# A change to a kernel

A Trainium2 kernel in raw Bass. Each change is traced through the code before it is run; then its result is given, and at the end why.

## The inputs

From the reference program:

~~~python
kernel_name = 'mk_cond_seq_d2_seqx_r4_8fc394'
~~~

The reference program's inputs, by name, type and shape:

~~~text
x: float32 [64, 64, 256]
cond_1024: float32 [64, 256]
mask_BxS_bf0: bool [64, 64]
L0_cond_w_adaln1: float32 [512, 256]
L0_cond_b_adaln1: float32 [512]
L0_cond_w_adaln2: float32 [512, 256]
L0_cond_b_adaln2: float32 [512]
L0_cond_wq: float32 [256, 256]
L0_cond_bq: float32 [256]
L0_cond_wk: float32 [256, 256]
L0_cond_bk: float32 [256]
L0_cond_wv: float32 [256, 256]
L0_cond_bv: float32 [256]
L0_cond_wo: float32 [256, 256]
L0_cond_bo: float32 [256]
L0_cond_w1: float32 [1024, 256]
L0_cond_b1: float32 [1024]
L0_cond_w2: float32 [256, 1024]
L0_cond_b2: float32 [256]
L1_cond_Wc: float32 [256, 1536]
L1_cond_bc: float32 [1536]
L1_cond_Wq: float32 [256, 256]
L1_cond_bq: float32 [256]
L1_cond_Wk: float32 [256, 256]
L1_cond_bk: float32 [256]
L1_cond_Wv: float32 [256, 256]
L1_cond_bv: float32 [256]
L1_cond_Wo: float32 [256, 256]
L1_cond_bo: float32 [256]
L1_cond_W1: float32 [256, 1024]
L1_cond_b1: float32 [1024]
L1_cond_W2: float32 [1024, 256]
L1_cond_b2: float32 [256]
~~~

## The kernel

This version passes the check below. Parts that the changes do not touch are left out, as marked.

~~~python
from contextlib import ExitStack
import numpy as np
import concourse.bass as bass
from concourse import mybir
from concourse.alu_op_type import AluOpType as ALU
ACT = mybir.ActivationFunctionType
AX = mybir.AxisListType
F32 = mybir.dt.float32
F32R = mybir.dt.float32r
U8 = mybir.dt.uint8
P = 128
B, S, H = 64, 64, 256
NH = 16
HD = H // NH
MLP = 1024
EPS = 1e-5
GB = 4
G = GB * S
T = G // P
C = H // P
NG = B // GB
HC = MLP // P
HP = HC // 2
ROUNDS = NG // 2 - 1
HT = 4
RT = 2
PAIR = 2 * (HD + 1)
NPAIR = NH // 2
# ... lines 29 to 37 left out
COLS, NCOLS = {}, 0
# ... lines 39 to 43 left out
class Unit:
    def __init__(self, r, c):
        self.static = isinstance(r, int)
        self.index = 4 * r + c
        self.layer = c % 4 // 2
        self.stream = c % 2
        self.turn = r + c // 4
        self.group = 2 * r + 2 * (c // 4) + c % 2
def build(nc, x, cond_t, mask, pieces, cols, rows, ident_in, out):
    ctx = ExitStack()
    with ctx:
        def sb(name, shape, dt=F32):
            return ctx.enter_context(nc.sbuf_tensor(name, shape, dt))
# ... lines 57 to 63 left out
        wvo = [[sb(f"wvo{l}{h}", [P, C, 2 * H], F32R) for h in ("hi", "lo")] for l in range(2)]
        w1 = [[sb(f"w1{l}{h}", [P, 2, C, MLP // 2], F32R) for h in ("hi", "lo")] for l in range(2)]
        w2 = [[sb(f"w2{l}{h}", [P, HC, H], F32R) for h in ("hi", "lo")] for l in range(2)]
        ring = sb("ring", [P, RING, PIECE])
        ident = sb("ident", [P, P])
        col = sb("col", [P, NCOLS])
        row = sb("row", [P, len(ROWS), H])
        mask8 = sb("mask8", [P, NG * T, S], U8)
# ... lines 72 to 77 stand in the diff
        xres = [sb(f"xres{s}", [P, T, H]) for s in "AB"]
        xout = sb("xout", [P, T, H])
        gate_rows = xout[0:B, :, :]
        part = [sb(f"part{w}", [P, T, H]) for w in range(2)]
        gate = [sb(f"gate{w}", [P, T, H]) for w in range(2)]
# ... lines 83 to 87 left out
        mod = [sb(f"mod{w}", [P, C, G]) for w in range(2)]
        nrm = [[sb(f"nrm{w}{h}", [P, C, G], F32R) for h in ("hi", "lo")] for w in range(2)]
        maskf = sb("maskf", [P, T, S])
        qt = sb("qt", [P, C, G])
        kt = sb("kt", [P, C, G])
        kheads = sb("kheads", [P, C, HT, G])
        vt = sb("vt", [P, T, H])
        vswap = sb("vswap", [P, T, H])
        vpairs = sb("vpairs", [P, GB, NPAIR, PAIR])
        prob = sb("prob", [P, T, RT, C * HT, S])
        top = sb("top", [P, T, RT, C * HT])
        probt = sb("probt", [P, T, RT, 4, P])
        inv = sb("inv", [P, T, NH])
        yn = sb("yn", [P, T, H])
        yt = [sb(f"yt{h}", [P, C, G], F32R) for h in ("hi", "lo")]
        hid = sb("hid", [P, 2, 2, G])
        ht = [sb(f"ht{h}", [P, HC, G], F32R) for h in ("hi", "lo")]
# ... lines 105 to 123 stand in the diff
                eng.wait_ge(s[name], per * (u.index - back) + k)
        def await_group(eng, name, u, back=0, per=1, k=1):
            if not u.static or u.group >= back:
                eng.wait_ge(s[name], per * (u.group - back) + k)
        def await_alone(eng, name, u, back=0, per=1, k=1):
            if not u.static or u.index >= back:
                eng.wait_ge(s[name], per * (u.index - back) + k)
# ... lines 131 to 149 stand in the diff
            return ap.bitcast(F32)
        def split_parts(name):
            kind, l = name[:2], int(name[2])
            if kind == "qk":
                return [w[:, :, :].rearrange("p c n -> p (c n)") for w in wqk[l]]
            if kind == "vo":
                return [w[:, :, :].rearrange("p c n -> p (c n)") for w in wvo[l]]
            part_no = "ab".index(name[3])
# ... lines 158 to 161 left out
        def await_piece(eng, name):
            n = PIECES.index(name)
            eng.wait_ge(s[f"piece_in{n % RING}"], 16 * (n // RING) + 16)
        def staged(name):
            return ring[:, PIECES.index(name) % RING, :]
        def run_slots(eng, slot):
# ... lines 168 to 170 left out
            with eng.Fori(1, ROUNDS) as i:
                for q in range(1, 5):
                    slot(Unit(i, q), Unit(i, q - 1), Unit(i, q + 1))
            for q in range(1, 4):
                slot(Unit(ROUNDS, q), Unit(ROUNDS, q - 1), Unit(ROUNDS, q + 1) if q < 3 else None)
            slot(None, Unit(ROUNDS, 3), None)
        block = ctx.enter_context(nc.Block())
        @block.sync
        def _(sp):
# ... lines 180 to 186 stand in the diff
                for half in range(2):
                    sp.dma_start(gate[w][64 * half:64 * half + 64, :, :],
                                 gates_g[u.group, w, half].partition_broadcast(64)).then_inc(s[f"gate_in{w}"], 16)
            def load_piece(n):
                if n >= RING:
                    old = PIECES[n - RING]
                    if old in ADAPTIVE:
                        sp.wait_ge(s["ada_mm"], ADAPTIVE.index(old) + 1)
                    else:
                        sp.wait_ge(s["w_hi"], SPLIT.index(old) + 1)
                        sp.wait_ge(s["w_lo"], SPLIT.index(old) + 1)
                sp.dma_start(ring[:, n % RING, :], pieces[n]).then_inc(s[f"piece_in{n % RING}"], 16)
            load_x(Unit(0, 0))
            sp.dma_start(ident[:, :], ident_in).then_inc(s["const_in"], 16)
            sp.dma_start(cond[:, :, :], cond_t.rearrange("(c p) b -> p c b", p=P)).then_inc(s["const_in"], 16)
            sp.dma_start(col[:, :], cols).then_inc(s["const_in"], 16)
            load_piece(0)
            load_piece(1)
            sp.dma_start(row[:, :, :], rows.partition_broadcast(P)).then_inc(s["const_in"], 16)
# ... lines 206 to 212 left out
            sp.wait_ge(s["ada_read"], ADA_READS)
            sp.dma_start(gates_dram.rearrange("w b f -> b w f"), gate_rows[:, :, :]).then_inc(s["gate_out"], 16)
            sp.wait_ge(s["gate_out"], 16)
            def swap_values(u):
                await_unit(sp, "v_done", u)
                await_unit(sp, "vpairs_done", u, back=1, per=4, k=4)
                for half in range(2):
                    sp.dma_start(vswap[64 * half:64 * half + 64, :, :], vt[64 - 64 * half:128 - 64 * half, :, :])\
                      .then_inc(s["v_swapped"], 16)
            def slot(a, m, nx):
                if a is not None:
                    swap_values(a)
                if m is not None and m.layer == 1:
                    load_gate(1, m)
# ... lines 227 to 233 stand in the diff
                    if q in (2, 3):
                        load_x(Unit(i, q + 2))
                    slot(Unit(i, q), Unit(i, q - 1), Unit(i, q + 1))
            slot(Unit(0, 0), None, Unit(0, 1))
            round_(0)
            with sp.Fori(1, ROUNDS) as i:
# ... lines 240 to 243 left out
            sp.wait_ge(s["out_stored"], 16 * NG)
        @block.tensor
        def _(pe):
            def product(o, n_k, lhs, rhs, moving=False, lo_wait=None):
                for k in range(n_k):
                    for weight in range(2):
                        pair = (weight, 0) if moving else (0, weight)
                        pe.matmul(o, lhs(k, pair[0]), rhs(k, pair[1]), start=(k == 0 and weight == 0), stop=False)
                if lo_wait is not None:
                    lo_wait()
# ... lines 254 to 259 stand in the diff
                    for c in range(C):
                        mm = pe.transpose(bk[:, c * G + t * P:c * G + (t + 1) * P],
                                          src[:, t, c * P:(c + 1) * P], ident[:, :])
                return mm
            def turn_norm0(u):
                await_unit(pe, "xn0", u, per=T, k=T)
                turn(xn[0], b_turn).then_inc(s["turned0"], 1)
            def adaptive(name):
                n = ADAPTIVE.index(name)
                await_piece(pe, name)
                if n:
                    pe.wait_ge(s["ada_read"], sum(READS[:n]))
# ... lines 272 to 275 left out
                for j in FEATURE_CHUNKS[name]:
                    for k in range(C):
                        mm = pe.matmul(b_mlp[:, j * B:(j + 1) * B], w[:, k, j * P:(j + 1) * P], cc[:, k, :],
                                       start=(k == 0), stop=(k == C - 1))
                if name in GATE_COLUMNS:
                    a = GATE_COLUMNS[name]
                    for k in range(C):
                        mm = pe.matmul(b_mlp[0:B, 256:512], cc[:, k, :], w[:, k, a:a + H],
                                       start=(k == 0), stop=(k == C - 1))
                mm.then_inc(s["ada_mm"], 1)
            def project(u):
                w, x_ = wqk[u.layer], nrm[0]
                await_unit(pe, "hi0", u)
                for which, name, free in ((1, "k_mm", "pt_dve"), (0, "q_mm", "pt_act")):
                    await_unit(pe, free, u, back=1, per=T, k=1)
                    for c in range(C):
                        a = which * H + c * P
                        mm = product(b_mix[which][:, c * G:(c + 1) * G], C, lambda k, h: w[h][:, k, a:a + P],
                                     lambda k, h: x_[h][:, k, :], moving=True,
                                     lo_wait=lambda: which == 1 and c == 0 and await_unit(pe, "lo0", u))
# ... lines 296 to 321 stand in the diff
            def hidden(u, a):
# ... lines 323 to 358 stand in the diff
                    mm.then_inc(s["pt_mm"], 1)
            def values(u, t):
                for r in range(RT):
                    if t == 0 and r == 0:
                        await_alone(pe, "vpairs_done", u, per=4, k=4)
                    await_alone(pe, ("pt_act", "pt_dve")[r], u, per=T, k=t + 1)
                    for q in range(4):
                        pair = 4 * (q // 2) + 2 * r + q % 2
                        for j in range(2):
                            mm = pe.matmul(b_y[t][64 * j:64 * j + 64, pair * PAIR:(pair + 1) * PAIR],
                                           probt[:, t, r, q, 64 * j:64 * j + 64], vpairs[:, 2 * t + j, pair, :],
                                           start=True, stop=True)
                mm.then_inc(s["pv_mm"], 1)
            def turn_y(u):
                await_unit(pe, "y_done", u, per=T, k=T)
# ... lines 374 to 384 stand in the diff
            def slot(a, m, nx):
                first = m is None
                if a is not None:
# ... lines 388 to 398 stand in the diff
                if first:
                    for name in ADAPTIVE[1:]:
                        adaptive(name)
                if a is not None:
                    turn_probs(a, m, 0)
# ... lines 404 to 416 stand in the diff
            run_slots(pe, slot)
        @block.scalar
        def _(act):
            def split_hi(name):
# ... lines 421 to 427 stand in the diff
                    await_unit(act, "v_mm", u, back=1)
                act.activation(nrm[w][0][:, :, :], mod[w][:, :, :], ACT.Copy).then_inc(s[f"hi{w}"], 1)
            act.wait_ge(s["const_in"], 16 * CONSTS)
            act.activation(silu_cond[:, :, :], cond[:, :, :], ACT.Silu).then_inc(s["silu"], 1)
            for name in PIECES[:EARLY]:
                if name in SPLIT:
                    split_hi(name)
            norm_hi(0, Unit(0, 0))
            def slot(a, m, nx):
                if a is not None:
                    for name, dst in (("k", kt), ("q", qt)):
                        await_unit(act, f"{name}_mm", a)
                        if name == "q":
                            await_unit(act, "score_mm", a, back=1, per=4, k=4)
                        else:
                            await_unit(act, "kheads_done", a, back=1, per=HT, k=HT)
                        for c in range(C):
                            act.activation(dst[:, c, :], b_mix["qk".index(name)][:, c * G:(c + 1) * G], ACT.Identity,
                                           bias=c_(f"b{name}{a.layer}", c)).then_inc(s[f"{name}_done"], 1)
                if m is not None:
                    norm_hi(1, m)
# ... lines 449 to 461 stand in the diff
                    for name in PIECES[EARLY:]:
                        if name in SPLIT:
                            split_hi(name)
                if a is not None:
                    for t in range(T):
                        for r in range(RT):
                            await_unit(act, "shifted", a, per=4, k=2 * t + r + 1)
                            act.activation(prob[:, t, r], prob[:, t, r], ACT.Exp, scale=SCORE_SCALE[a.layer])\
                               .then_inc(s["exp_done"], 1)
                    for t in range(T):
                        await_unit(act, "pt_mm", a, per=4, k=2 * t + 1)
                        await_unit(act, "pv_mm", a, back=1, per=T, k=T)
                        act.activation(probt[:, t, 0], b_pt[t][0][:, :].rearrange("p (q n) -> p q n", q=4), ACT.Copy)\
                           .then_inc(s["pt_act"], 1)
                    await_unit(act, "y_turned", a)
                    await_unit(act, "wo_mm", a, back=1)
# ... lines 478 to 483 stand in the diff
            def split_lo(name):
                dve.wait_ge(s["w_hi"], SPLIT.index(name) + 1)
                hi, lo = split_parts(name)
                dve.tensor_tensor(lo, staged(name), raw(hi), ALU.subtract).then_inc(s["w_lo"], 1)
            def adaptive(name):
                n = ADAPTIVE.index(name)
                dve.wait_ge(s["ada_mm"], n + 1)
                for j, (dst, chunk, plus) in FEATURE_TARGETS(name, scale, shift).items():
                    dve.tensor_scalar(dst[:, chunk, :], b_mlp[:, j * B:(j + 1) * B], c_(name, j), plus,
                                      ALU.add, ALU.add).then_inc(s["ada_read"], 1)
                if name in GATE_COLUMNS:
# ... lines 495 to 503 stand in the diff
                await_unit(dve, f"aggr{w}", u, per=T, k=T)
                dve.tensor_scalar(var_eps[w][:, :], moments[w][:, :, 1], EPS, None, ALU.add).then_inc(s[f"var{w}"], 1)
            def normed(w, u, src):
                await_unit(dve, f"rstd{w}", u)
                await_unit(dve, f"turned{w}", u, back=1)
                for t in range(T):
                    dve.tensor_scalar(xn[w][:, t, :], src[:, t, :], moments[w][:, t, 0:1], rstd[w][:, t:t + 1],
# ... lines 511 to 542 stand in the diff
                else:
                    await_unit(dve, "v_done", u)
                    await_unit(dve, "pv_mm", u, back=1, per=T, k=T)
                for odd in range(2):
                    half = slice(64 * odd, 64 * odd + 64)
# ... lines 548 to 555 stand in the diff
                    await_unit(dve, "score_mm", u, per=4, k=k)
                    await_unit(dve, "pt_mm", u, back=1, per=4, k=4)
                    if u.layer == 0:
                        dve.tensor_tensor(dst, src, maskf[:, t, :].unsqueeze(1).broadcast_to([P, C * HT, S]),
                                          ALU.add).then_inc(s["masked"], 1)
                        await_group(dve, "masked", u, per=4, k=k)
                        src = dst
                    dve.tensor_reduce(top[:, t, r, :], src, AX.X, ALU.max).then_inc(s["topped"], 1)
                    await_unit(dve, "topped", u, per=4, k=k)
                    dve.tensor_tensor(dst, src, top[:, t, r, :].unsqueeze(2).broadcast_to([P, C * HT, S]),
                                      ALU.subtract).then_inc(s["shifted"], 1)
            dve.memset(vpairs[:, :, :, :], 0.0).then_inc(s["dve_ready"], 1)
            dve.wait_ge(s["dve_ready"], 1)
            dve.memset(vpairs[0:64, :, :, HD:HD + 1], 1.0).then_inc(s["dve_ready"], 1)
            dve.memset(vpairs[64:128, :, :, PAIR - 1:PAIR], 1.0).then_inc(s["dve_ready"], 1)
# ... lines 571 to 584 stand in the diff
                    await_unit(dve, "score_mm", a, back=1, per=4, k=4)
# ... lines 586 to 611 stand in the diff
                            split_lo(name)
# ... lines 613 to 713 stand in the diff
ADA_READS = sum(READS)
CONSTS = 6
def FEATURE_TARGETS(name, scale, shift):
    one, none = (scale, 1.0), (shift, 0.0)
    parts = {"ada1": {0: (one, 0, 0), 2: (none, 0, 0)}, "ada2": {0: (one, 0, 1), 2: (none, 0, 1)},
             "c0": {0: (none, 1, 0), 2: (one, 1, 0)}, "c1": {2: (none, 1, 1)}, "c2": {0: (one, 1, 1)}}[name]
    return {j + c: (kind[0][l][w], c, kind[1]) for j, (kind, l, w) in parts.items() for c in range(C)}
# ... lines 721 to 759 left out
~~~

## The check

Each version is built for the chip and then run in the instruction-level simulator with its race detector on. The run must end, and the outputs must be finite and agree with the reference within bounds. A version can fail by a data race, a semaphore race, a deadlock, NaN or inf, wrong values, a read of memory that it has not written, or a refusal by the build. The simulator fills memory that was never written with NaN and refuses most reads of bytes that still belong to an earlier tile. The race detector takes semaphore waits and drains, with what follows from them, as order. Queue order serves between TensorE's matmuls and transposes, except in the row-tile case below; on another engine it does not order a compute instruction's write after an earlier compute instruction's read, whatever the distance. It also counts as data races, when nothing orders them, two engines on one PSUM bank and 32-partition quadrant, reads included; two matmuls from different row tiles of one tiling mode into one bank and quadrant; and two Pool instructions in which different Q7 cores both read or both write the same 16 partitions, the cores being counted from each operand's start partition. A wait on an engine's compute instruction covers its earlier compute instructions. Most reads of SBUF or PSUM bytes last written under another tensor's name are refused, padding included.

## Change 1, to the kernel above

~~~diff
--- before.py
+++ after.py
@@ -72,6 +72,7 @@
         cond = sb("cond", [P, C, B])
         silu_cond = sb("silu_cond", [P, C, B])
         minus_half = sb("minus_half", [P, T])
+        table_probe = sb("table_probe", [P, 1])
         scale = [[sb(f"scale{l}{w}", [P, C, B]) for w in range(2)] for l in range(2)]
         shift = [[sb(f"shift{l}{w}", [P, C, B]) for w in range(2)] for l in range(2)]
         xin = [sb(f"xin{s}", [P, T, H]) for s in "AB"]
@@ -105,19 +106,21 @@
         b_turn = bank("b_turn")
         b_mix = [bank("b_mix0"), bank("b_mix1")]
         b_score = [[bank(f"b_score{t}{r}") for r in range(RT)] for t in range(T)]
+        b_hid = b_mix + [b_turn, b_mix[0]]
         b_y = [b_score[t][0] for t in range(T)]
         b_wo = b_score[0][1]
         b_yt = b_score[1][1]
+        b_v = b_score[1][1]
         b_pt = [b_mix, [b_score[1][1], b_score[0][1]]]
         b_mlp = bank("b_mlp")
         names = """const_in xin_A xin_B gate_in0 gate_in1 gate_out out_stored piece_in0 piece_in1 piece_in2
             w_hi w_lo ada_mm ada_read pool_ready dve_ready silu
-            stat0 aggr0 var0 rstd0 xn0 turned0 scaled0 mod0 hi0 lo0
-            stat1 aggr1 var1 rstd1 xn1 turned1 scaled1 mod1 hi1 lo1
+            stat0 aggr0 var0 rstd0 xn0 turned0 mod0 hi0 lo0
+            stat1 aggr1 var1 rstd1 xn1 turned1 mod1 hi1 lo1 gelu_table
             q_mm k_mm v_mm q_done k_done kheads_done v_done v_swapped vpairs_done score_mm mask_ready masked topped shifted exp_done
             pt_mm pt_act pt_dve pv_mm inv_done y_done y_turned y_hi y_lo wo_mm
-            w1_mm h_f32 h_hi h_lo w2_mm
-            base0 sum0 gated0 res0 base1 sum1 gated1 res1""".split()
+            w1_mm h_f32 h_hi h_lo_pool h_lo_dve w2_mm
+            gate_bias0 base0 gated0 res0 gate_bias1 base1 gated1 res1""".split()
         s = {n: ctx.enter_context(nc.semaphore(f"s_{n}")) for n in names}
         def await_unit(eng, name, u, back=0, per=1, k=1):
             if not u.static or u.index >= back:
@@ -131,19 +134,12 @@
                 eng.nop(nofuse=True)
         def await_x(eng, u):
             eng.wait_ge(s["xin_" + "AB"[u.stream]], 16 * u.turn + 16)
-        def await_residual(eng, w, u):
-            if u.layer == 0:
-                await_unit(eng, f"sum{w}", u)
-            else:
-                await_group(eng, f"res{w}", u)
         def c_(name, j):
             return col[:, COLS[name][0] + j:COLS[name][0] + j + 1]
         def row_all(name):
             return row[:, ROWS.index(name), :].unsqueeze(1).broadcast_to([P, T, H])
-        def tokens(m, u):
-            return m[:, :, bass.ds(u.group * GB, GB)].unsqueeze(3).broadcast_to([P, C, GB, S])
-        def by_seq(ap):
-            return ap.rearrange("p c (b s) -> p c b s", b=GB)
+        def of_seq(m, u, c, b):
+            return m[:, c, bass.ds(u.group * GB + b, 1)]
         def by_chunk(bk):
             return bk[:, :].rearrange("p (c n) -> p c n", c=2)
         def raw(ap):
@@ -180,7 +176,8 @@
             def load_x(u):
                 if not u.static or u.turn >= 1:
                     sp.wait_ge(s["xn0"], T * (u.index - 4) + T)
-                    sp.wait_ge(s["base0"], u.group - 2 + 1)
+                    sp.wait_ge(s["base0"], u.index - 4 + 1)
+                    sp.nop(nofuse=True)
                 sp.dma_start(xin[u.stream][:, :, :], x_g[u.group]).then_inc(s["xin_" + "AB"[u.stream]], 16)
             def load_gate(w, u):
                 await_group(sp, f"gated{w}", u, back=1)
@@ -227,7 +224,7 @@
                 if a is not None and a.layer == 1:
                     load_gate(0, a)
                 if m is not None and m.layer == 1:
-                    await_group(sp, "res1", m)
+                    await_alone(sp, "res1", m)
                     sp.dma_start(out_g[m.group], xout[:, :, :]).then_inc(s["out_stored"], 16)
             def round_(i):
                 for q in range(1, 5):
@@ -254,6 +251,19 @@
                 for k in range(n_k):
                     mm = pe.matmul(o, lhs(k, 0 if moving else 1), rhs(k, 1 if moving else 0), start=False,
                                    stop=(k == n_k - 1))
+                return mm
+            def out_products(bk, n_k, x_, w, cols_, hi_wait, lo_wait):
+                for t in range(T):
+                    for k in range(n_k):
+                        hi_wait(t, k)
+                        for weight in range(2):
+                            pe.matmul(bk[:, t * H:(t + 1) * H], x_[0][:, k, t * P:(t + 1) * P], w[weight][:, k, cols_],
+                                      start=(k == 0 and weight == 0), stop=False)
+                lo_wait()
+                for t in range(T):
+                    for k in range(n_k):
+                        mm = pe.matmul(bk[:, t * H:(t + 1) * H], x_[1][:, k, t * P:(t + 1) * P], w[0][:, k, cols_],
+                                       start=False, stop=(k == n_k - 1))
                 return mm
             def turn(src, bk):
                 for t in range(T):
@@ -296,26 +306,28 @@
                     mm.then_inc(s[name], 1)
                 if u.static and u.index == 0:
                     pe.wait_ge(s["w_lo"], SPLIT.index("vo0") + 1)
-                await_unit(pe, "q_done", u, per=C, k=C)
+                await_unit(pe, "y_lo", u, back=1)
                 for t in range(T):
-                    mm = product(b_mix[0][:, t * H:(t + 1) * H], C, lambda k, h: x_[h][:, k, t * P:(t + 1) * P],
+                    mm = product(b_v[:, t * H:(t + 1) * H], C, lambda k, h: x_[h][:, k, t * P:(t + 1) * P],
                                  lambda k, h: wvo[u.layer][h][:, k, 0:H])
                 mm.then_inc(s["v_mm"], 1)
-            def scores(u, t):
-                for r in range(RT):
-                    if t == 0 and r == 0:
-                        await_alone(pe, "kheads_done", u, per=HT, k=HT)
-                    if r == 0:
-                        await_alone(pe, "y_done", u, back=1, per=T, k=t + 1)
-                    else:
-                        await_alone(pe, ("sum0", "y_lo")[t], u, back=1)
-                    rows_ = slice(64 * r, 64 * r + 64)
-                    for c in range(C):
-                        for j in range(2):
-                            b = slice((2 * t + j) * S, (2 * t + j + 1) * S)
-                            mm = pe.matmul(b_score[t][r][64 * j:64 * j + 64, c * HT * S:(c + 1) * HT * S],
-                                           qt[rows_, c, b], kheads[rows_, c, :, b], start=True, stop=True)
-                    mm.then_inc(s["score_mm"], 1)
+            def scores(u, t, r):
+                if t == 0 and r == 0:
+                    await_alone(pe, "kheads_done", u, per=HT, k=HT)
+                    await_alone(pe, "q_done", u, per=C, k=C)
+                if r == 0:
+                    await_alone(pe, "y_done", u, back=1, per=T, k=t + 1)
+                elif t == 0:
+                    await_alone(pe, "res0", u, back=1)
+                else:
+                    await_alone(pe, "v_done", u)
+                rows_ = slice(64 * r, 64 * r + 64)
+                for c in range(C):
+                    for j in range(2):
+                        b = slice((2 * t + j) * S, (2 * t + j + 1) * S)
+                        mm = pe.matmul(b_score[t][r][64 * j:64 * j + 64, c * HT * S:(c + 1) * HT * S],
+                                       qt[rows_, c, b], kheads[rows_, c, :, b], start=True, stop=True)
+                mm.then_inc(s["score_mm"], 1)
             def turn_norm1(u):
                 await_unit(pe, "xn1", u, per=T, k=T)
                 turn(xn[1], b_turn).then_inc(s["turned1"], 1)
@@ -323,36 +335,37 @@
                 w = w1[u.layer]
                 await_unit(pe, "hi1", u)
                 for jp in range(HP):
-                    if jp >= 2:
-                        await_unit(pe, "h_hi", u, per=HC, k=2 * (jp - 1))
+                    if jp == 3:
+                        await_unit(pe, "h_hi", u, per=HC, k=2)
+                    elif jp == 2:
+                        await_unit(pe, "mod1", u, per=C * GB, k=C * GB)
                     elif a is not None:
-                        await_unit(pe, ("v_done", "k_done")[jp], a, per=(1, C)[jp], k=(1, C)[jp])
+                        await_unit(pe, ("q_done", "k_done")[jp], a, per=C, k=C)
                     else:
                         await_unit(pe, ("pt_act", "pt_dve")[jp], u, per=T, k=1)
                     for e in range(2):
                         j = 2 * jp + e
                         hc = slice(j % 4 * P, j % 4 * P + P)
-                        mm = product(b_mix[jp % 2][:, e * G:(e + 1) * G],
+                        mm = product(b_hid[jp][:, e * G:(e + 1) * G],
                                      C, lambda k, h: w[h][:, j // 4, k, hc], lambda k, h: nrm[1][h][:, k, :],
                                      moving=True, lo_wait=lambda: j == 0 and await_unit(pe, "lo1", u))
                     mm.then_inc(s["w1_mm"], 1)
             def mlp_out(u):
-                await_unit(pe, "sum1", u, back=1)
-                def hidden_hi(k, h):
-                    if t == 0 and h == 0 and k % 2 == 0:
+                await_unit(pe, "res1", u, back=1)
+                def hidden_hi(t, k):
+                    if t == 0 and k % 2 == 0:
                         await_unit(pe, "h_hi", u, per=HC, k=k + 2)
-                    return ht[h][:, k, t * P:(t + 1) * P]
-                for t in range(T):
-                    mm = product(b_mlp[:, t * H:(t + 1) * H], HC, hidden_hi, lambda k, h: w2[u.layer][h][:, k, :],
-                                 lo_wait=lambda: t == 0 and await_unit(pe, "h_lo", u, per=HP, k=HP))
-                mm.then_inc(s["w2_mm"], 1)
+                def hidden_lo():
+                    await_unit(pe, "h_lo_pool", u, per=HP // 2, k=HP // 2)
+                    await_unit(pe, "h_lo_dve", u, per=HP // 2, k=HP // 2)
+                out_products(b_mlp, HC, ht, w2[u.layer], slice(0, H), hidden_hi, hidden_lo).then_inc(s["w2_mm"], 1)
             def turn_probs(u, m, t):
                 for r in range(RT):
                     await_unit(pe, "exp_done", u, per=4, k=r + 1 if t == 0 else 4)
                     if t == 0 and m is not None:
-                        await_unit(pe, "h_hi", m, per=HC, k=2 * (2 + r + 1))
+                        await_unit(pe, "h_hi", m, per=HC, k=(8, 4)[r])
                     elif t == 0:
-                        await_unit(pe, ("v_done", "k_done")[r], u, per=(1, C)[r], k=(1, C)[r])
+                        await_unit(pe, ("q_done", "k_done")[r], u, per=C, k=C)
                     for q in range(4):
                         mm = pe.transpose(b_pt[t][r][:, q * P:(q + 1) * P],
                                           prob[:, t, r, 2 * q:2 * q + 2, :].rearrange("p h k -> p (h k)"), ident[:, :])
@@ -374,11 +387,8 @@
                 turn(yn, b_yt).then_inc(s["y_turned"], 1)
             def attention_out(u):
                 await_unit(pe, "y_hi", u)
-                for t in range(T):
-                    mm = product(b_wo[:, t * H:(t + 1) * H], C, lambda k, h: yt[h][:, k, t * P:(t + 1) * P],
-                                 lambda k, h: wvo[u.layer][h][:, k, H:2 * H],
-                                 lo_wait=lambda: t == 0 and await_unit(pe, "y_lo", u))
-                mm.then_inc(s["wo_mm"], 1)
+                out_products(b_wo, C, yt, wvo[u.layer], slice(H, 2 * H), lambda t, k: None,
+                             lambda: await_unit(pe, "y_lo", u)).then_inc(s["wo_mm"], 1)
             pe.wait_ge(s["const_in"], 16 * CONSTS)
             turn_norm0(Unit(0, 0))
             adaptive("ada1")
@@ -388,11 +398,13 @@
                     if first:
                         pe.wait_ge(s["w_lo"], SPLIT.index("qk0") + 1)
                     project(a)
+                    scores(a, 0, 0)
                 if m is not None:
                     turn_norm1(m)
                 if a is not None:
-                    scores(a, 0)
-                    scores(a, 1)
+                    scores(a, 0, 1)
+                    scores(a, 1, 0)
+                    scores(a, 1, 1)
                 if m is not None:
                     hidden(m, a)
                     mlp_out(m)
@@ -404,13 +416,13 @@
                     turn_probs(a, m, 1)
                     values(a, 0)
                     values(a, 1)
-                    turn_y(a)
                     if nx is not None:
                         if m is None:
-                            await_unit(pe, "scaled0", a)
+                            await_unit(pe, "mod0", a, per=C * GB, k=C * GB)
                         else:
-                            await_unit(pe, "scaled1", m)
+                            await_unit(pe, "h_hi", m, per=HC, k=6)
                         turn_norm0(nx)
+                    turn_y(a)
                     attention_out(a)
                 if first:
                     pe.wait_ge(s["w_lo"], len(SPLIT))
@@ -421,7 +433,7 @@
                 await_piece(act, name)
                 act.activation(split_parts(name)[0], staged(name), ACT.Copy).then_inc(s["w_hi"], 1)
             def norm_hi(w, u):
-                await_unit(act, f"mod{w}", u)
+                await_unit(act, f"mod{w}", u, per=C * GB, k=C * GB)
                 if w == 1:
                     await_unit(act, "w1_mm", u, back=1, per=HP, k=HP)
                 else:
@@ -449,13 +461,14 @@
                     await_unit(act, "w2_mm", m, back=1)
                     for jp in range(HP):
                         await_unit(act, "w1_mm", m, per=HP, k=jp + 1)
+                        taken = ("h_lo_pool", "h_lo_dve")[jp % 2]
                         if jp >= 2:
-                            await_unit(act, "h_lo", m, per=HP, k=jp - 1)
+                            await_unit(act, taken, m, per=HP // 2, k=1)
                         else:
-                            await_unit(act, "h_lo", m, back=1, per=HP, k=HP)
+                            await_unit(act, taken, m, back=1, per=HP // 2, k=HP // 2)
                         for e in range(2):
                             j = 2 * jp + e
-                            src, bias = b_mix[jp % 2][:, e * G:(e + 1) * G], c_(f"b1{m.layer}", j)
+                            src, bias = b_hid[jp][:, e * G:(e + 1) * G], c_(f"b1{m.layer}", j)
                             act.activation(hid[:, jp % 2, e, :], src, ACT.Gelu, bias=bias).then_inc(s["h_f32"], 1)
                             act.activation(ht[0][:, j, :], src, ACT.Gelu, bias=bias).then_inc(s["h_hi"], 1)
                 else:
@@ -478,6 +491,8 @@
                     act.activation(yt[0][:, :, :], by_chunk(b_yt), ACT.Copy).then_inc(s["y_hi"], 1)
                     if nx is not None:
                         norm_hi(0, nx)
+                    await_unit(act, "gelu_table", a, back=1)
+                    act.activation(table_probe[:, :], col[:, 0:1], ACT.Gelu).then_inc(s["gelu_table"], 1)
             run_slots(act, slot)
         @block.vector
         def _(dve):
@@ -495,9 +510,10 @@
                     w = 0 if name == "c1" else 1
                     dve.tensor_tensor(gate_rows[:, w, :], b_mlp[0:B, 256:512], row[0:B, ROWS.index(f"bg{w}"), :],
                                       ALU.add).then_inc(s["ada_read"], 1)
-            def moments_of(w, u, src):
+            def stats_of(w, u, src):
                 for t in range(T):
                     dve.bn_stats(stats[w][:, t, :], src[:, t, :]).then_inc(s[f"stat{w}"], 1)
+            def variance_of(w, u):
                 await_alone(dve, f"stat{w}", u, per=T, k=T)
                 for t in range(T):
                     dve.bn_aggr(moments[w][:, t, :], stats[w][:, t, :]).then_inc(s[f"aggr{w}"], 1)
@@ -511,32 +527,35 @@
                                       ALU.subtract, ALU.mult).then_inc(s[f"xn{w}"], 1)
             def source(u):
                 return xin[u.stream] if u.layer == 0 else xres[u.stream]
-            def times_scale(w, u):
+            def modulate(w, u):
                 await_unit(dve, f"turned{w}", u)
                 await_unit(dve, f"lo{w}", u, back=1)
-                dve.tensor_tensor(by_seq(mod[w][:, :, :]), by_seq(by_chunk(b_turn)), tokens(scale[u.layer][w], u),
-                                  ALU.mult).then_inc(s[f"scaled{w}"], 1)
+                for c in range(C):
+                    for b in range(GB):
+                        at = slice(b * S, (b + 1) * S)
+                        dve.tensor_scalar(mod[w][:, c, at], by_chunk(b_turn)[:, c, at], of_seq(scale[u.layer][w], u, c, b),
+                                          of_seq(shift[u.layer][w], u, c, b), ALU.mult, ALU.add)\
+                           .then_inc(s[f"mod{w}"], 1)
             def norm_lo(w, u):
                 await_unit(dve, f"hi{w}", u)
                 dve.tensor_tensor(nrm[w][1][:, :, :], mod[w][:, :, :], raw(nrm[w][0][:, :, :]), ALU.subtract)\
                    .then_inc(s[f"lo{w}"], 1)
-            def take_product(w, u, bk, bias):
+            def residual(w, u, bk):
                 await_unit(dve, ("wo_mm", "w2_mm")[w], u)
-                if u.layer == 0:
-                    await_group(dve, f"base{w}", u)
-                    dve.tensor_tensor(xres[u.stream][:, :, :], by_chunk(bk), part[w][:, :, :], ALU.add)\
-                       .then_inc(s[f"sum{w}"], 1)
-                    return
-                dve.tensor_tensor(part[w][:, :, :], by_chunk(bk), row_all(bias), ALU.add).then_inc(s[f"sum{w}"], 1)
-            def add_gated(w, u):
-                if u.layer == 0:
-                    return
-                await_group(dve, f"gated{w}", u)
-                if w == 1 and not (u.static and u.group == 0):
-                    dve.wait_ge(s["out_stored"], 16 * u.group)
-                dst = xres[u.stream] if w == 0 else xout
-                dve.tensor_tensor(dst[:, :, :], xres[u.stream][:, :, :], part[w][:, :, :], ALU.add)\
-                   .then_inc(s[f"res{w}"], 1)
+                last = w == 1 and u.layer == 1
+                dst = (xout if last else xres[u.stream])[:, :, :]
+                product = by_chunk(bk)
+                if u.layer == 1:
+                    dve.wait_ge(s[f"gate_in{w}"], 32 * u.group + 32)
+                    if last and not (u.static and u.group == 0):
+                        dve.wait_ge(s["out_stored"], 16 * u.group)
+                    await_unit(dve, f"base{w}", u)
+                    dve.tensor_tensor(dst, product, gate[w][:, :, :], ALU.mult).then_inc(s[f"gated{w}"], 1)
+                    await_group(dve, f"gated{w}", u)
+                    product = dst
+                else:
+                    await_unit(dve, f"base{w}", u)
+                dve.tensor_tensor(dst, product, part[w][:, :, :], ALU.add).then_inc(s[f"res{w}"], 1)
             def pair_values(u, swapped):
                 if swapped:
                     await_unit(dve, "v_swapped", u, per=32, k=32)
@@ -548,8 +567,8 @@
                     src = (vt, vswap)[swapped][half, :, :].rearrange("p t (n o d) -> p t n o d", n=NPAIR, o=2)
                     dve.tensor_copy(vpairs[half, odd ^ swapped:GB:2, :, odd * (HD + 1):odd * (HD + 1) + HD],
                                     src[:, :, :, odd, :]).then_inc(s["vpairs_done"], 1)
-            def softmax(u, t):
-                for r in range(RT):
+            def softmax(u, t, rs=range(RT)):
+                for r in rs:
                     k = 2 * t + r + 1
                     src = b_score[t][r][:, :].rearrange("p (h k) -> p h k", h=C * HT)
                     dst = prob[:, t, r]
@@ -571,14 +590,21 @@
             dve.wait_ge(s["dve_ready"], 3)
             dve.wait_ge(s["const_in"], 16 * CONSTS)
             await_x(dve, Unit(0, 0))
-            moments_of(0, Unit(0, 0), xin[0])
+            stats_of(0, Unit(0, 0), xin[0])
+            variance_of(0, Unit(0, 0))
             normed(0, Unit(0, 0), xin[0])
             adaptive("ada1")
             dve.wait_ge(s["ada_read"], READS[0])
-            times_scale(0, Unit(0, 0))
+            modulate(0, Unit(0, 0))
             split_lo("qk0")
             split_lo("vo0")
             norm_lo(0, Unit(0, 0))
+            def lo_of_hidden(jp, u):
+                await_unit(dve, "h_hi", u, per=HC, k=2 * jp + 2)
+                if jp == 1:
+                    await_unit(dve, "w2_mm", u, back=1)
+                dve.tensor_tensor(ht[1][:, 2 * jp:2 * jp + 2, :], hid[:, jp % 2], raw(ht[0][:, 2 * jp:2 * jp + 2, :]),
+                                  ALU.subtract).then_inc(s["h_lo_dve"], 1)
             def slot(a, m, nx):
                 if a is not None:
                     await_unit(dve, "k_done", a, per=C, k=C)
@@ -586,26 +612,35 @@
                     for j in range(HT):
                         dve.tensor_scalar(kheads[:, :, j, :], kt[:, :, :], c_("head", j), None, ALU.mult)\
                            .then_inc(s["kheads_done"], 1)
+                if m is not None:
+                    normed(1, m, xres[m.stream])
+                if a is not None:
                     await_unit(dve, "v_mm", a)
                     await_unit(dve, "vpairs_done", a, back=1, per=4, k=4)
-                    dve.tensor_tensor(vt[:, :, :], by_chunk(b_mix[0]), row_all(f"bv{a.layer}"), ALU.add)\
+                    dve.tensor_tensor(vt[:, :, :], by_chunk(b_v), row_all(f"bv{a.layer}"), ALU.add)\
                        .then_inc(s["v_done"], 1)
+                if m is not None:
+                    modulate(1, m)
+                if a is not None:
                     pair_values(a, 0)
-                if m is not None:
-                    times_scale(1, m)
-                if a is not None:
                     if a.layer == 0:
                         await_group(dve, "masked", a, back=1, per=4, k=4)
                         dve.tensor_scalar(maskf[:, :, :], mask8[:, bass.ds(a.group * T, T), :], -BIG, BIG,
                                           ALU.mult, ALU.mult).then_inc(s["mask_ready"], 1)
                         await_group(dve, "mask_ready", a)
+                if m is not None:
+                    norm_lo(1, m)
+                if a is not None:
                     softmax(a, 0)
-                if m is not None:
-                    norm_lo(1, m)
-                if a is not None:
-                    softmax(a, 1)
-                if m is not None:
-                    take_product(1, m, b_mlp, f"b2{m.layer}")
+                    softmax(a, 1, [0])
+                if m is not None:
+                    lo_of_hidden(1, m)
+                if a is not None:
+                    softmax(a, 1, [1])
+                    pair_values(a, 1)
+                if m is not None:
+                    lo_of_hidden(3, m)
+                    residual(1, m, b_mlp)
                 else:
                     for name in PIECES[3:]:
                         if name in SPLIT:
@@ -613,101 +648,88 @@
                         else:
                             adaptive(name)
                     dve.wait_ge(s["ada_read"], ADA_READS)
-                if a is not None:
-                    pair_values(a, 1)
-                    for t in range(T):
-                        await_unit(dve, "pt_mm", a, per=4, k=2 * t + 2)
-                        await_unit(dve, "pv_mm", a, back=1, per=T, k=T)
-                        dve.tensor_copy(probt[:, t, 1], b_pt[t][1][:, :].rearrange("p (q n) -> p q n", q=4))\
-                           .then_inc(s["pt_dve"], 1)
-                if m is not None:
-                    add_gated(1, m)
+                def take_probs(t):
+                    await_unit(dve, "pt_mm", a, per=4, k=2 * t + 2)
+                    await_unit(dve, "pv_mm", a, back=1, per=T, k=T)
+                    dve.tensor_copy(probt[:, t, 1], b_pt[t][1][:, :].rearrange("p (q n) -> p q n", q=4))\
+                       .then_inc(s["pt_dve"], 1)
+                def take_y(t):
+                    sums = b_y[t][:, 0:NPAIR * PAIR].rearrange("p (h n) -> p h n", h=NH)
+                    await_unit(dve, "pv_mm", a, per=T, k=t + 1)
+                    dve.reciprocal(inv[:, t, :], sums[:, :, HD]).then_inc(s["inv_done"], 1)
+                    await_unit(dve, "inv_done", a, per=T, k=t + 1)
+                    await_unit(dve, "y_turned", a, back=1)
+                    dve.tensor_tensor(yn[:, t, :].rearrange("p (h d) -> p h d", h=NH), sums[:, :, 0:HD],
+                                      inv[:, t, :].unsqueeze(2).broadcast_to([P, NH, HD]), ALU.mult)\
+                       .then_inc(s["y_done"], 1)
+                if a is None:
+                    return
+                take_probs(0)
                 if nx is not None:
                     if nx.layer == 0:
                         await_x(dve, nx)
                     else:
-                        await_residual(dve, 1, m)
-                    moments_of(0, nx, source(nx))
-                if a is not None:
-                    for t in range(T):
-                        sums = b_y[t][:, 0:NPAIR * PAIR].rearrange("p (h n) -> p h n", h=NH)
-                        await_unit(dve, "pv_mm", a, per=T, k=t + 1)
-                        dve.reciprocal(inv[:, t, :], sums[:, :, HD]).then_inc(s["inv_done"], 1)
-                        await_unit(dve, "inv_done", a, per=T, k=t + 1)
-                        await_unit(dve, "y_turned", a, back=1)
-                        dve.tensor_tensor(yn[:, t, :].rearrange("p (h d) -> p h d", h=NH), sums[:, :, 0:HD],
-                                          inv[:, t, :].unsqueeze(2).broadcast_to([P, NH, HD]), ALU.mult)\
-                           .then_inc(s["y_done"], 1)
-                        if t == 0 and nx is not None:
-                            normed(0, nx, source(nx))
-                    if nx is not None:
-                        times_scale(0, nx)
-                    await_unit(dve, "y_hi", a)
-                    dve.tensor_tensor(yt[1][:, :, :], by_chunk(b_yt), raw(yt[0][:, :, :]), ALU.subtract)\
-                       .then_inc(s["y_lo"], 1)
-                    if nx is not None:
-                        norm_lo(0, nx)
-                    take_product(0, a, b_wo, f"bo{a.layer}")
-                    add_gated(0, a)
-                    await_residual(dve, 0, a)
-                    moments_of(1, a, xres[a.stream])
-                    normed(1, a, xres[a.stream])
+                        await_unit(dve, "res1", m)
+                    stats_of(0, nx, source(nx))
+                take_probs(1)
+                if nx is not None:
+                    variance_of(0, nx)
+                take_y(0)
+                if nx is not None:
+                    normed(0, nx, source(nx))
+                take_y(1)
+                if nx is not None:
+                    modulate(0, nx)
+                await_unit(dve, "y_hi", a)
+                dve.tensor_tensor(yt[1][:, :, :], by_chunk(b_yt), raw(yt[0][:, :, :]), ALU.subtract)\
+                   .then_inc(s["y_lo"], 1)
+                if nx is not None:
+                    norm_lo(0, nx)
+                residual(0, a, b_wo)
+                await_unit(dve, "res0", a)
+                stats_of(1, a, xres[a.stream])
+                variance_of(1, a)
             run_slots(dve, slot)
         @block.gpsimd
         def _(pool):
             def inverse_root(w, u):
                 await_unit(pool, f"var{w}", u)
                 pool.tensor_tensor(rstd[w][:, :], var_eps[w][:, :], minus_half[:, :], ALU.pow).then_inc(s[f"rstd{w}"], 1)
-            def plus_shift(w, u):
-                await_unit(pool, f"scaled{w}", u)
-                pool.tensor_tensor(by_seq(mod[w][:, :, :]), by_seq(mod[w][:, :, :]), tokens(shift[u.layer][w], u),
-                                   ALU.add).then_inc(s[f"mod{w}"], 1)
-            def base(w, u, src, bias):
-                pool.tensor_tensor(part[w][:, :, :], src[:, :, :], row_all(bias), ALU.add).then_inc(s[f"base{w}"], 1)
-            def gated(w, u):
-                await_unit(pool, f"sum{w}", u)
-                pool.wait_ge(s[f"gate_in{w}"], 32 * u.group + 32)
-                pool.tensor_tensor(part[w][:, :, :], part[w][:, :, :], gate[w][:, :, :], ALU.mult)\
-                    .then_inc(s[f"gated{w}"], 1)
+            def base(w, u, src):
+                await_unit(pool, f"res{w}", u, back=1)
+                bias = row_all(ROW_OF[w] + str(u.layer))
+                if u.layer == 1:
+                    pool.wait_ge(s[f"gate_in{w}"], 32 * u.group + 32)
+                    pool.tensor_tensor(part[w][:, :, :], gate[w][:, :, :], bias, ALU.mult).then_inc(s[f"gate_bias{w}"], 1)
+                    await_group(pool, f"gate_bias{w}", u)
+                    bias = part[w][:, :, :]
+                pool.tensor_tensor(part[w][:, :, :], src[:, :, :], bias, ALU.add).then_inc(s[f"base{w}"], 1)
             pool.memset(minus_half[:, :], -0.5).then_inc(s["pool_ready"], 1)
             pool.wait_ge(s["pool_ready"], 1)
             inverse_root(0, Unit(0, 0))
             pool.wait_ge(s["const_in"], 16 * CONSTS)
-            pool.wait_ge(s["ada_read"], READS[0])
-            plus_shift(0, Unit(0, 0))
             def slot(a, m, nx):
-                if a is not None and a.layer == 0:
-                    await_x(pool, a)
-                    if m is not None:
-                        await_residual(pool, 0, m)
-                    base(0, a, xin[a.stream], "bo0")
-                if m is not None:
-                    if m.layer == 0:
-                        await_unit(pool, "sum0", m)
-                        if m.stream == 1:
-                            await_unit(pool, "sum1", m, back=1)
-                        elif not m.static or m.group > 0:
-                            pool.wait_ge(s["res1"], m.group)
-                        base(1, m, xres[m.stream], "b20")
-                    plus_shift(1, m)
-                    for jp in range(HP):
+                if m is not None:
+                    inverse_root(1, m)
+                if a is not None:
+                    if a.layer == 0:
+                        await_x(pool, a)
+                    else:
+                        await_unit(pool, "res1", a, back=2)
+                    base(0, a, xin[a.stream] if a.layer == 0 else xres[a.stream])
+                if m is not None:
+                    await_unit(pool, "res0", m)
+                    base(1, m, xres[m.stream])
+                    for jp in (0, 2):
                         await_unit(pool, "h_hi", m, per=HC, k=2 * jp + 2)
                         if jp == 0:
                             await_unit(pool, "w2_mm", m, back=1)
                         pool.tensor_tensor(ht[1][:, 2 * jp:2 * jp + 2, :], hid[:, jp % 2], raw(ht[0][:, 2 * jp:2 * jp + 2, :]),
-                                           ALU.subtract).then_inc(s["h_lo"], 1)
-                    if m.layer == 1:
-                        gated(1, m)
+                                           ALU.subtract).then_inc(s["h_lo_pool"], 1)
                 if nx is not None:
                     inverse_root(0, nx)
-                    if m is None:
-                        pool.wait_ge(s["ada_read"], ADA_READS)
-                    plus_shift(0, nx)
-                if a is not None:
-                    if a.layer == 1:
-                        gated(0, a)
-                    inverse_root(1, a)
             run_slots(pool, slot)
+ROW_OF = ("bo", "b2")
 FEATURE_CHUNKS = {"ada1": range(4), "ada2": range(4), "c0": range(4), "c1": (2, 3), "c2": (0, 1)}
 GATE_COLUMNS = {"c1": 0, "c2": H}
 READS = [len(FEATURE_CHUNKS[n]) + (n in GATE_COLUMNS) for n in ADAPTIVE]
~~~

### Trace

1. Hunks, in the diff's order.
 - Adds `table_probe` [P,1].
 - Adds `b_hid` (mix0, mix1, turn, mix0) and `b_v = b_score[1][1]`.
 - Semaphores: `scaled*`, `sum*` and `h_lo` go; `gelu_table`, `h_lo_pool`, `h_lo_dve` and `gate_bias*` come.
 - `await_residual`, `tokens` and `by_seq` go; `of_seq` comes.
 - SP: `load_x` waits on `base0` by unit, and the store waits on `res1` by unit.
 - PE: adds `out_products`; V moves to `b_v`; `scores` is split by r; the `hidden` banks and waits change; `turn_norm0` moves before `turn_y`.
 - ACT: `norm_hi` waits for 8 counts of `mod`; the hid waits are split; a Gelu probe is added.
 - DVE: `modulate`, `residual`, `lo_of_hidden` and a reordered slot.
 - Pool: `base` now takes the gate times bias; the lo parts are jp 0 and 2 only.

2. `b_v` shares a bank with `b_yt`, `b_score[1][1]` and `b_pt[1][0]`. Could V overwrite something still being read? `project` has `await_unit(pe, "y_lo", u, back=1)`. DVE's `y_lo` follows `y_hi`, so both readers of `b_yt` are finished. The previous probabilities in that bank were read before `values` passed `pt_act`. The next write, `scores(a,1,1)`, waits `v_done`, which follows DVE's read of `by_chunk(b_v)`. Closed by those waits.

3. `b_hid` for m. jp0 waits `q_done` (mix0) and jp1 waits `k_done` (mix1). jp2 goes into `b_turn` after `mod1` reaches C*GB = 8 for this unit, so every `modulate(1,m)` read is finished. jp3 returns to mix0 after `h_hi` count 2, meaning j = 0 and 1 were both read by ACT. `turn_probs(a,m,0)` waits 8 for mix0 and 4 for mix1. `turn_norm0(nx)` waits 6, which covers jp2's read of `b_turn`. With m None, `mod0` at 8 does that job. In the last slot (a None), jp0 and jp1 wait on the unit's own `pt_act` and `pt_dve`. The bank reuse is ordered.

4. Hidden lo parts: HP = 4, so each new semaphore gains 2 per unit. Pool takes jp 0 and 2 from hid[:,0]; DVE takes jp 1 and 3 from hid[:,1]. ACT at jp2 waits `h_lo_pool` k=1, and at jp3 `h_lo_dve` k=1. For the next unit it waits for both counts of each. Each lo writer waits `w2_mm` back=1 before rewriting `ht[1]`. `hidden_lo` waits for 2 and 2. No hid buffer is overwritten early.

5. Can the new order lock? DVE goes `kheads_done`, `normed(1,m)`, `v_done`, `modulate(1,m)`. PE goes project, `scores(a,0,0)`, `turn_norm1`, the other scores. `normed(1,m)` needs `rstd1`, the first Pool action of the slot, fed by the previous slot's `variance_of(1,a)`. `scores(1,1)` needs `v_done`, which needs only `v_mm` and earlier work. ACT's jp3 needs DVE's jp1 subtraction, placed after `softmax(a,1,[0])`, whose score PE issues before `hidden`. DVE's `softmax(a,1,[1])` also reads a score issued before `hidden`. Pool waits `gate_in0`, loaded after `v_done`; that does not depend on Pool's later work. In the first slot m is None and the adaptives run as before. No cycle is seen.

6. `residual`. In layer 1, dst = product·gate, then + part, where part = gate·bias + source. The algebra holds: (product + bias)·gate + source. In layer 0, dst = product + (source + bias). `await_group` on `gated{w}` separates the two instructions. The write to `xres` follows Pool's read through `base{w}`, and the `normed` reads through `wo_mm` or `w2_mm`, which follow the transposes that waited on xn. `xout` waits `out_stored`, 16 per group. `res1` now counts every unit, and SP's `await_alone` uses index + 1. `part[w]` is rewritten after `res{w}` back=1. These are ordered.

7. `modulate`: eight instructions, [P,64] each, one PSUM tensor and two fp32 [P,1] scalars; that is legal for VectorE. Sequence b sits at columns b·64 of each chunk, as the transposes place it. `mod` is rewritten after `lo{w}` back=1, which itself follows `hi{w}`. The moments reused by `variance_of(0,nx)` were read by `normed(0,a)`, covered by `turned0(a)`. Scales and shifts are written by DVE and waited for through `ada_read`. The probe reads `col`, loaded by DMA before ACT's wait on `const_in`, and its own writes are chained by `gelu_table`.

8. `out_products` changes the order of accumulation. Before, `product` ran per t: all hi matmuls, then all lo, before t = 1 began. Now the first loop runs both t with `start=(k == 0 and weight == 0)`, and only then does the second loop add `x_[1]` with `start=False`. Both t write one bank: `bk[:, t*H:(t+1)*H]` with H = 256, so columns 0–255 and 256–511 of a 512-fp32 bank, on the same 128 partitions. Does the second start disturb the first group?

9. By the Trainium skill's page on PSUM, a first matmul clears the written-bits over the whole 2 KiB bank in each quadrant it writes, not just its own columns; a second group opened there makes the first one's next plain matmul overwrite. Run by hand for `b_wo`, C = 2:
 - t=0, k=0, weight=0, start: bits of 0–511 cleared, 0–255 set. Three more matmuls add.
 - t=1, k=0, weight=0, start: bits of 0–511 cleared again, 256–511 set. Three more add.
 - Lo pass, t=0, k=0, start=False: bits of 0–255 are clear, so the hi sum is overwritten by lo·w_hi. k=1 adds to that.
 - Lo pass, t=1: bits set, adds correctly.

 So tokens of t=0 keep only the lo residue of y times the output weight, a small number instead of the projection.

10. `mlp_out` does the same in `b_mlp` with HC = 8: t=0 retains only `ht[1]`·w2. Does any line between restore the bits? `lo_wait()` only waits, and no other matmul touches the bank there. PE queue order makes the sequence the same on every run. The data stay finite, and no semaphore is affected. `project`, `scores` and `values` keep their complete groups one after another, so they are unaffected.

11. Forecast. Waits, bank handovers and slot order close in steps 2 to 7. The certain fault is the accumulation order: in every unit, half the tokens lose the attention output and the MLP output except for their lo parts. The error is far beyond rounding and reaches the outputs through the residual. The run should end and give finite, wrong numbers.

Verdict before the run: it gives wrong values (chance of passing: 4 in 100).

### Result

The version deadlocked.

~~~text
DeadlockException: Deadlock detected!
simulate(): machine quiescent with 31 timeline(s) still parked — deadlock:
  core 0 I-3773: parked on SemWait { wait: SyncWait { sync_type: semaphore, id: 108, ant_name: Some("s_piece_in1"), wait_mode: sem_ge_imm, wait_value: Some(48), wait_reg: None }, receive_overhead_ns: 8 }
  core 0 I-409: parked on SemWait { wait: SyncWait { sync_type: semaphore, id: 109, ant_name: Some("s_piece_in2"), wait_mode: sem_ge_imm, wait_value: Some(48), wait_reg: None }, receive_overhead_ns: 12 }
  core 0 I-4668: parked on SemWait { wait: SyncWait { sync_type: semaphore, id: 143, ant_name: Some("s_v_swapped"), wait_mode: sem_ge_imm, wait_value: Some(32), wait_reg: None }, receive_overhead_ns: 7 }
[cut]
~~~

## Trying a fix

Step 5 took the first slot's order as unchanged. The cut message shows `s_v_swapped` awaited at 32: `pair_values(a, 1)` for unit 0. The change puts that call before the `m is None` branch, hence before DVE's `adaptive` and `split_lo` work. SP waits for `ada_read` at `ADA_READS` before its first `swap_values`, so the two DMAs of 16 never start. SP's piece loads also need DVE's `w_lo` and PE's `ada_mm` progress; the waits for 48 on `s_piece_in1` and `s_piece_in2` are for pieces 7 and 8, as 16*(n//3)+16 = 48, likely stuck behind this. The repair must serve the adaptives first in that slot only, keeping the new steady order. Independently, step 9's second `start` in `out_products` would spoil the sums; one start per bank keeps its loop order.

~~~diff
--- before.py
+++ after.py
@@ -259,5 +259,5 @@
                         for weight in range(2):
                             pe.matmul(bk[:, t * H:(t + 1) * H], x_[0][:, k, t * P:(t + 1) * P], w[weight][:, k, cols_],
-                                      start=(k == 0 and weight == 0), stop=False)
+                                      start=(t == 0 and k == 0 and weight == 0), stop=False)
                 lo_wait()
                 for t in range(T):
@@ -638,5 +638,6 @@
                 if a is not None:
                     softmax(a, 1, [1])
-                    pair_values(a, 1)
+                    if m is not None:
+                        pair_values(a, 1)
                 if m is not None:
                     lo_of_hidden(3, m)
@@ -649,4 +650,5 @@
                             adaptive(name)
                     dve.wait_ge(s["ada_read"], ADA_READS)
+                    pair_values(a, 1)
                 def take_probs(t):
                     await_unit(dve, "pt_mm", a, per=4, k=2 * t + 2)
~~~

DVE now finishes every adaptive and weight split before it needs the swapped values, so SP can reach `swap_values`. Each unit still gives `vpairs_done` four counts. The start of t = 0 clears the bank's bits, so the first matmul of t = 1 overwrites and both lo passes add. The remaining risk is a race or a further cycle in the reordered slots, and left-out lines; none is seen in the printed waits. Chance of passing: 84 in 100.

The patched version stopped with an error in the simulator.

~~~text
RuntimeError: I-523: start=False matmul into b_score01 outside an open accumulation group in that PSUM bank (none started, already stopped, or the data belongs to another group): missing start=True?
~~~

### A second try, on top of the first

The run gets past the deadlock, so the first cause held. The new error comes from the first patch's treatment of `out_products`. I-523 is a `start=False` matmul into `b_score01`, the bank of `b_wo`, called from `attention_out`. With the start kept at `t == 0` alone, columns 256 to 511 never open a group: the first matmul of t = 1 has none. The message offers three readings; the stop of t = 0 before the last lo products of t = 1 is another candidate. The original two starts are no cure either, since step 9's second one clears the first group's bits. The two halves of one bank have to run as complete groups: start, hi, lo, stop for t = 0, then the same for t = 1, as `product` does. Changing the shared helper mends `b_wo` and `b_mlp` together.

~~~diff
--- before.py
+++ after.py
@@ -259,7 +259,7 @@
                         for weight in range(2):
                             pe.matmul(bk[:, t * H:(t + 1) * H], x_[0][:, k, t * P:(t + 1) * P], w[weight][:, k, cols_],
-                                      start=(t == 0 and k == 0 and weight == 0), stop=False)
-                lo_wait()
-                for t in range(T):
+                                      start=(k == 0 and weight == 0), stop=False)
+                    if t == 0:
+                        lo_wait()
                     for k in range(n_k):
                         mm = pe.matmul(bk[:, t * H:(t + 1) * H], x_[1][:, k, t * P:(t + 1) * P], w[0][:, k, cols_],
~~~

Each half gets its own start and stop, and no group is open when the next start clears the bank's bits; the finished half keeps its data. Hi waits still run per k in t = 0, and `lo_wait` comes before any read of the lo parts. The lo writers need nothing from the matmuls of t = 1, so no cycle arises. A race elsewhere in the reordered slots remains possible. Chance of passing: 87 in 100.

The patched version passed the check.

The pass confirms both repairs together, though the patched version was not run on a chip; the hunk in `out_products` was not run alone. It cures both faults. It gives up the change's order there: the hi products of t = 1 now follow `lo_wait`. The second try's "have to run as complete groups" is false for the chip: by the rule on the written-bits, one start per bank would also do. Its "never open a group", as a reason why the columns of t = 1 would need a start of their own, is false by the same rule: the start of t = 0 clears the whole bank's bits.

## Why change 1 failed

An engine's printed program stops at its wait, so a wait may not stand before work that its producer needs. That comes from the code; before the change, `pair_values(a, 1)` stood after the adaptive loop. A chip would hang too, since the engines' instruction streams meet only through semaphores.

The second fault is step 9's, by the bank-wide clearing that the Trainium skill's page on PSUM gives. `product` had protected these lines by finishing t = 0 before t = 1 started. With one start, the first try's sums would be right by that rule. The simulator refused one of its matmuls, and the message does not tell which. One reading is that `stop=(k == n_k - 1)` ended the bank's group at t = 0, before the last lo products of t = 1. The same page says that the last flag has no observable effect on hardware.

The trace in hindsight. Step 5 went wrong. It said "In the first slot m is None and the adaptives run as before" without walking DVE's first slot in its new order. Following `v_swapped` to its only producer, `swap_values`, closes the cycle from printed lines alone. Step 5 traced scores, hidden and gate loads, but never `v_swapped`.

Step 11 falls with it: the run does not end.

Steps 8 and 9 describe a second fault that holds by the rule above. The deadlock comes first, in the opening slot before `attention_out`, so no run showed the two starts' wrong sums.

To carry over. When a change moves a waiting call earlier in one engine's program, follow its semaphore to the producer, and check in the first slot separately whether that producer sits behind a wait fed by work the call has now overtaken.
